# A change to a kernel

A Trainium2 kernel in Tile for eight cores. Each change is traced through the code before it is run; then its result is given, and at the end why.

## The inputs

From the reference program:

~~~python
kernel_name = 'mk_xattn_ffn_d2_seqx_r4_e722a4'
~~~

The reference program's inputs, by name, type and shape, before any split over the cores:

~~~text
x: bfloat16 [4, 512, 512]
ctx_1024: bfloat16 [4, 512, 256]
fside_BxSx2_0: bfloat16 [4, 512, 2]
L0_xattn_Wq: bfloat16 [128, 256]
L0_xattn_bq: bfloat16 [128]
L0_xattn_Wk: bfloat16 [128, 256]
L0_xattn_bk: bfloat16 [128]
L0_ffn_router_weight: bfloat16 [512]
L0_ffn_router_bias: bfloat16 [1]
L0_ffn_w1: bfloat16 [512, 2048]
L0_ffn_b1: bfloat16 [2048]
L0_ffn_w2: bfloat16 [2048, 512]
L0_ffn_b2: bfloat16 [512]
L1_xattn_Wq: bfloat16 [512, 512]
L1_xattn_Wkv: bfloat16 [256, 1024]
L1_xattn_Wout: bfloat16 [512, 512]
L1_xattn_bout: bfloat16 [512]
L1_ffn_weight: bfloat16 [512, 512]
L1_ffn_bias: bfloat16 [512]
~~~

## The kernel

This version passes the check below. Parts that the changes do not touch are left out, as marked.

~~~python
import contextlib
import numpy as np
import concourse.bass as bass
from concourse import mybir
from concourse.libnrt import PhysicalAddress, get_dma_mask_from_physical, logical_to_physical_core_id
A = mybir.AluOpType
F = mybir.ActivationFunctionType
AX = mybir.AxisListType
BF = mybir.dt.bfloat16
F32 = mybir.dt.float32
EPS = 1e-5
MAGIC = 12582912.0
GUARD = 0.97 * (60.0 * 4.0) ** 2
def input_shard_spec():
    return {
        "x": (("core_a", "core_b"), "hbm", None),
        "ctx_1024": (("core_a", "core_b"), None, None),
        "fside_BxSx2_0": (("core_a", "core_b"), None, None),
    }
def route_to_rank0(arm, rank):
    base = arm.logical - arm.logical % 8
    dst = logical_to_physical_core_id(base, arm.node_id_4, trn_type="TRN2")
    src = logical_to_physical_core_id(base + rank, arm.node_id_4, trn_type="TRN2")
    return PhysicalAddress.from_phys(dst, node_id=arm.node_id_4), get_dma_mask_from_physical(src, dst)
def kernel(tc, ins, outs):
# ... lines 26 to 34 left out
    sgn = np.tile(np.array([-1.0, 1.0]), 4)
    cst = np.zeros((128, 36), np.float32)
    cst[:, 0:16] = np.tile(f8 * sgn, 2)[None]
    cst[:, 16:32] = np.tile(f8, 2)[None]
# ... lines 39 to 43 left out
    ENG = mybir.EngineType
# ... lines 45 to 49 left out
    ):
        mmp = stack.enter_context(tc.psum_pool(name="pre", bufs=8))
        def mm_ps(dt=F32):
            return mmp.tile([128, 512] if dt == F32 else [128, 1024], dt, name="mm")
        def lg_ps():
            return lgp.tile([128, 1024], F32, name="lg")
        def vcopy(d, s):
            nc.vector.tensor_copy(d, s)
        def acopy(d, s):
            nc.scalar.copy(d, s)
        cstt = sb.tile([128, 36], F32, name="cstt")
        pos = sb.tile([128, 4, 2], BF, name="pos")
        ident = sb.tile([128, 128], BF, name="ident")
        ctx_sb = sb.tile([128, 4, 256], BF, name="ctx_sb")
        wqk = sb.tile([128, 2, 256], BF, name="wqk")
        bqk = sb.tile([128, 2], BF, name="bqk")
        x_sb = sb.tile([128, 2, 512], BF, name="x_sb")
        wkv = sb.tile([128, 2, 1024], BF, name="wkv")
        w1 = sb.tile([128, 4, 2048], BF, name="w1")
        b1r = sb.tile([16, 128], BF, name="b1r")
        bc = sb.tile([128, 4, 512], BF, name="bc")
        rb = sb.tile([128, 1], BF, name="rb")
        w2 = sb.tile([128, 16, 512], BF, name="w2")
        wq1 = sb.tile([128, 4, 512], BF, name="wq1")
        wl = sb.tile([128, 4, 512], BF, name="wl")
        wout = sb.tile([128, 4, 512], BF, name="wout")
        every = [sb.tile([128, 2, 8, 256], BF, name=f"every{t}") for t in range(2)]
        mine = [sb.tile([128, 512], BF, name=f"mine{t}") for t in range(2)]
        ov = out.rearrange("b (h t p) d -> p t (b h) d", h=2, t=2)
        with (tc.collective(replica_groups=[list(range(8))], shared_outs=[every[0][:], every[1][:]], sems=4) as cc,
              tc.manual_schedule(engines={ENG.PE, ENG.Activation, ENG.SP, ENG.DVE, ENG.Pool})):
            nc.sync.dma_start(out=ctx_sb[:], in_=ctx_in.rearrange("(k p) c -> p k c", p=128))
            nc.scalar.dma_start(out=ident[:], in_=ident_d[:, :])
            nc.sync.dma_start(out=wqk[:, 1, :], in_=ins["L0_xattn_Wk"][:, :])
            nc.scalar.dma_start(out=pos[:], in_=pos_in.rearrange("(k p) c -> p k c", p=128))
            nc.scalar.dma_start(out=cstt[:], in_=cst_d[:, :])
            nc.sync.dma_start(out=wqk[:, 0, :], in_=ins["L0_xattn_Wq"][:, :])
            nc.sync.dma_start(out=x_sb[:], in_=x_in.rearrange("(t p) d -> p t d", p=128))
            nc.scalar.preload_act_table(F.Sin)
            nc.gpsimd.dma_start(out=bqk[:, 1:2], in_=ins["L0_xattn_bk"][:].unsqueeze(1))
            nc.gpsimd.dma_start(out=bqk[:, 0:1], in_=ins["L0_xattn_bq"][:].unsqueeze(1))
            nc.sync.dma_start(out=wkv[:, :, 512:1024], in_=ins["L1_xattn_Wkv"].rearrange("(k p) c -> p k c", p=128)[:, :, 512:1024])
            nc.sync.dma_start(out=wkv[:, :, 0:512], in_=ins["L1_xattn_Wkv"].rearrange("(k p) c -> p k c", p=128)[:, :, 0:512])
            nc.gpsimd.dma_start(out=b1r[:], in_=ins["L0_ffn_b1"].rearrange("(j p) -> j p", p=128))
            nc.gpsimd.dma_start(out=rb[:], in_=ins["L0_ffn_router_bias"][:].partition_broadcast(128))
            nc.gpsimd.dma_start(out=bc[:, 3, :], in_=ins["L0_ffn_router_weight"][:].partition_broadcast(128))
            for k in range(4):
                nc.sync.dma_start(out=w1[:, k, :], in_=ins["L0_ffn_w1"][k * 128:(k + 1) * 128, :])
            nc.sync.dma_start(out=bc[:, 0, :], in_=ins["L0_ffn_b2"][:].partition_broadcast(128))
            for k in range(4):
                nc.sync.dma_start(out=w2[:, 4 * k:4 * k + 4, :], in_=ins["L0_ffn_w2"][k * 512:(k + 1) * 512, :].rearrange("(k p) c -> p k c", p=128))
            nc.sync.dma_start(out=wq1[:], in_=ins["L1_xattn_Wq"].rearrange("(k p) c -> p k c", p=128))
            nc.sync.dma_start(out=bc[:, 1, :], in_=ins["L1_xattn_bout"][:].partition_broadcast(128))
            nc.sync.dma_start(out=wl[:], in_=ins["L1_ffn_weight"].rearrange("(k p) c -> p k c", p=128))
            nc.sync.dma_start(out=wout[:], in_=ins["L1_xattn_Wout"].rearrange("(k p) c -> p k c", p=128))
            nc.sync.dma_start(out=bc[:, 2, :], in_=ins["L1_ffn_bias"][:].partition_broadcast(128))
            neghalf = sb.tile([128, 1], F32, name="neghalf")
            nc.vector.memset(neghalf[:], -0.5)
            ones_f = sb.tile([128, 128], F32, name="ones_f")
            nc.vector.memset(ones_f[:], 1.0 / (512.0 * 512.0))
            vp = sb.tile([128, 4, 32, 18], BF, name="vp")
            nc.gpsimd.memset(vp[:, :, :, 16:18], 1.0)
            kr = sb.tile([128, 2, 4, 512], BF, name="kr")
            def transpose_to(ps, srcs, o=0):
                for i, s in enumerate(srcs):
                    nc.tensor.transpose(ps[:, o + i * 128:o + (i + 1) * 128], s, ident[:])
            def ln_st(pieces, tag):
                n = len(pieces)
                st = wk.tile([128, n, 6], F32, name="st_" + tag)
                for i, s in enumerate(pieces):
                    nc.vector.bn_stats(st[:, i, :], s)
                return st, tag
            def ln_ag(st, tag):
                mv = wk.tile([128, 2], F32, name="mv_" + tag)
                rs = wk.tile([128, 1], F32, name="rs_" + tag)
                nm = wk.tile([128, 1], F32, name="nm_" + tag)
                nc.vector.bn_aggr(mv[:], st[:])
                nc.vector.tensor_scalar_add(mv[:, 1:2], mv[:, 1:2], EPS)
                nc.gpsimd.tensor_tensor(rs[:], mv[:, 1:2], neghalf[:], op=A.pow)
                return mv, rs, nm
            def ln_s(pieces, tag):
                return ln_ag(*ln_st(pieces, tag))
            def ln_f(mv, rs, nm):
                nc.vector.tensor_scalar(nm[:], mv[:, 0:1], rs[:], -1.0, op0=A.mult, op1=A.mult)
                return rs, nm
            def ln_a(pieces, tag):
                return ln_f(*ln_s(pieces, tag))
            def ln_h(src, rs, nm, h, act=True):
                nc.vector.tensor_scalar(h[:, 0:256], src[:, 0:256], rs[:], nm[:], op0=A.mult, op1=A.add)
                if act:
                    nc.scalar.activation(h[:, 256:512], src[:, 256:512], F.Identity, bias=nm[:], scale=rs[:])
                else:
                    nc.vector.tensor_scalar(h[:, 256:512], src[:, 256:512], rs[:], nm[:], op0=A.mult, op1=A.add)
            def ln_t(h, hT, act=True):
                hTf = hT.rearrange("p a b -> p (a b)")
                if not act:
                    ps = mm_ps(BF)
                    transpose_to(ps, [h[:, i * 128:(i + 1) * 128] for i in range(4)])
                    vcopy(hTf, ps[:, 0:512])
                    return
                for o in range(2):
                    ps = mm_ps(BF)
                    transpose_to(ps, [h[:, (2 * o + i) * 128:(2 * o + i + 1) * 128] for i in range(2)])
                    (acopy if o else vcopy)(hTf[:, 256 * o:256 * o + 256], ps[:, 0:256])
            def ln_b(src, rs, nm, h, hT, act=True):
                ln_h(src, rs, nm, h, act)
                ln_t(h, hT, act)
            ctxT = sb.tile([128, 2, 512], BF, name="ctxT")
            wqkT = sb.tile([128, 4, 128], BF, name="wqkT")
# ... lines 159 to 165 left out
            posf = sb.tile([128, 4, 2], F32, name="posf")
            ang = sb.tile([128, 4, 2, 16], F32, name="ang")
            kk = sb.tile([128, 4, 2, 16], F32, name="kk")
            sc = sb.tile([128, 4, 2, 16], BF, name="sc")
            scq = sb.tile([128, 2, 2, 16], BF, name="scq")
            bqkf = sb.tile([128, 2], F32, name="bqkf")
            nc.vector.tensor_copy(bqkf[:], bqk[:])
            h0 = sb.tile([128, 2, 512], BF, name="h0")
            h0T = sb.tile([128, 2, 4, 128], BF, name="h0T")
            qkT = sb.tile([128, 2, 512], BF, name="qkT")
# ... lines 176 to 196 left out
            kraw = sb.tile([128, 4, 512], BF, name="kraw")
            kro = sb.tile([128, 4, 512], BF, name="kro")
            ksw = sb.tile([128, 4, 512], BF, name="ksw")
            def kv_mm(ps, k, v):
                for j in range(2):
                    nc.tensor.matmul(ps, lhsT=ctxT[:, j, k * 128:(k + 1) * 128], rhs=wkv[:, j, 512 * v:512 * v + 512], start=j == 0, stop=j == 1)
            def v_ev(ps, k, eng):
                (vcopy if eng else acopy)(vp[:, k, :, 0:16], ps.rearrange("p (h e) -> p h e", h=32))
            def k_ev(ps, k):
                nc.scalar.copy(kraw[:, k, :], ps)
            def rope(eng, dst, sw, src, cs):
                n = src.shape[1]
                eng[0].tensor_tensor(dst, src, cs[:, 0, :].unsqueeze(1).to_broadcast([128, n, 16]), op=A.mult)
                s4 = src.rearrange("p h (a b) -> p h a b", b=2)
                w4 = sw.rearrange("p h (a b) -> p h a b", b=2)
                c4 = cs[:, 1, :].rearrange("p (a b) -> p a b", b=2)
                for b in range(2):
                    eng[1].tensor_tensor(w4[:, :, :, b], s4[:, :, :, 1 - b], c4[:, :, b].unsqueeze(1).to_broadcast([128, n, 8]), op=A.mult)
            gmax = {}
            def guard_k(k):
                gmax[k] = guard_n2(n2k[:, k:k + 1], kraw[:, k, :])
            def guard_q(t):
                gmax[4 + t] = guard_n2(n2[:, 1 + t:2 + t], qro[:, t, :])
            def k_rope_a(k):
                v = lambda a: a.rearrange("p (h e) -> p h e", h=32)
                rope((nc.vector, nc.gpsimd), v(kro[:, k, :]), v(ksw[:, k, :]), v(kraw[:, k, :]), sc[:, k])
            def k_rope_b(k):
                nc.vector.tensor_tensor(kro[:, k, :], kro[:, k, :], ksw[:, k, :], op=A.add)
            def k_T(k, eng):
                ps = mm_ps(BF)
                transpose_to(ps, [kro[:, k, c * 128:(c + 1) * 128] for c in range(4)])
                for g in range(2):
                    rows = slice(64 * g, 64 * g + 64)
                    (acopy, vcopy)[eng[g]](kr[rows, g, :, k * 128:(k + 1) * 128], ps[rows, 0:512].rearrange("p (c n) -> p c n", c=4))
            n2k = sb.tile([128, 4], F32, name="n2k")
            n2 = sb.tile([128, 3], F32, name="n2")
            n2b = sb.tile([128, 2], BF, name="n2b")
            g1 = sb.tile([1, 2], F32, name="g1")
            safe = [sb.tile([1, 1], mybir.dt.int32, name=f"safe{t}") for t in range(2)]
            def guard_n2(dst, src):
                sq = wk.tile([128, 32, 16], F32, name="sq")
                hn = wk.tile([128, 32, 1], F32, name=f"hn{len(gmax)}")
                nc.gpsimd.tensor_tensor(sq[:].rearrange("p h e -> p (h e)"), src, src, op=A.mult)
                n = 8
                while n:
                    nc.gpsimd.tensor_tensor(sq[:, :, 0:n] if n > 1 else hn[:], sq[:, :, 0:n], sq[:, :, n:2 * n], op=A.add)
                    n //= 2
                return lambda: nc.vector.tensor_reduce(dst, hn[:, :, 0], axis=AX.X, op=A.max)
            attT = sb.tile([128, 4, 512], BF, name="attT")
# ... lines 246 to 252 left out
            ats = [sb.tile([128, 512], BF, name=f"at{m}") for m in range(4)]
            nms = [wk.tile([128, 1], F32, name=f"nm{m}") for m in range(4)]
            sms = [wk.tile([128, 1], F32, name=f"sm{m}") for m in range(4)]
            xps = [None, None]
            atp = [None] * 4
            def at_max(m):
                nc.vector.tensor_reduce(nms[m][:], eps_[m], axis=AX.X, op=A.max, negate=True)
            def at_exp(m):
                nc.scalar.activation(ats[m][:], eps_[m], F.Exp, bias=nms[m][:], accum_out=sms[m][:])
            def at_rec(m):
                nc.vector.reciprocal(sms[m][:], sms[m][:])
            def at_norm(m):
                nc.vector.tensor_scalar_mul(ats[m][:], ats[m][:], sms[m][:])
            def at_T(m):
                atp[m] = mm_ps(BF)
                transpose_to(atp[m], [ats[m][:, n * 128:(n + 1) * 128] for n in range(4)])
            def at_copy(m, eng):
                (vcopy if eng else acopy)(attT[:, :, m * 128:(m + 1) * 128], atp[m][:, 0:512].rearrange("p (a b) -> p a b", a=4))
            def h0_apply(t):
                nc.gpsimd.tensor_scalar(h0[:, t, :], x_sb[:, t, :], l0[t][1][:], l0[t][2][:], op0=A.mult, op1=A.add)
            def h0_T(t, eng):
                ps = mm_ps(BF)
                transpose_to(ps, [h0[:, t, i * 128:(i + 1) * 128] for i in range(4)])
                (vcopy if eng else acopy)(h0T[:, t].rearrange("p a b -> p (a b)"), ps[:, 0:512])
            def x1_id(t):
                xps[t] = [mm_ps()[:, 0:256] for _ in range(2)]
                for hh in range(2):
                    nc.tensor.matmul(xps[t][hh], lhsT=ident[:], rhs=x_sb[:, t, 256 * hh:256 * hh + 256], start=True, stop=False, skip_group_check=True)
            def x1_mm(m, t):
                for n in range(4):
                    nc.tensor.matmul(xps[t][m // 2][:, (m % 2) * 128:(m % 2) * 128 + 128], lhsT=h0T[:, t, n, :], rhs=attT[:, n, m * 128:(m + 1) * 128],
                                     start=False, stop=n == 3, skip_group_check=True)
            def kv_new(k, v):
                ps = mm_ps()
                kv_mm(ps[:], k, v)
                return ps[:]
            b1c = sb.tile([128, 16], F32, name="b1c")
# ... lines 290 to 330 left out
            h1 = sb.tile([128, 2, 512], BF, name="h1")
            h1T = sb.tile([128, 2, 4, 128], BF, name="h1T")
            s1 = sb.tile([128, 2, 512], F32, name="s1")
            sig = sb.tile([128, 2], F32, name="sig")
            def ln1_h(t):
                rs, nm = l1[t][1], l1[t][2]
                nc.vector.tensor_scalar(h1[:, t, 0:256], xps[t][0], rs[:], nm[:], op0=A.mult, op1=A.add)
                nc.scalar.activation(h1[:, t, 256:512], xps[t][1], F.Identity, bias=nm[:], scale=rs[:])
# ... lines 339 to 355 left out
            x2 = sb.tile([128, 2, 512], F32, name="x2")
            x2b = sb.tile([128, 2, 512], BF, name="x2b")
            h2 = sb.tile([128, 2, 512], BF, name="h2")
            h2T = sb.tile([128, 2, 4, 128], BF, name="h2T")
            gT = sb.tile([128, 2, 16, 128], BF, name="gT")
            def ffn1(t, q, j0=0, j1=4):
                ps = mm_ps()
                for jj in range(j0, j1):
                    f = 4 * q + jj
                    for k in range(4):
                        nc.tensor.matmul(ps[:, jj * 128:jj * 128 + 128], lhsT=w1[:, k, f * 128:(f + 1) * 128], rhs=h1T[:, t, k, :],
                                         start=k == 0, stop=k == 3, skip_group_check=True)
                for jj in range(j0, j1):
                    f = 4 * q + jj
                    nc.scalar.activation(gT[:, t, f, :], ps[:, jj * 128:jj * 128 + 128], F.Gelu_apprx_tanh, bias=b1c[:, f:f + 1])
            hbs = [wk.tile([128, 1], F32, name=f"hb{t}") for t in range(2)]
            def router(t):
                sco = wk.tile([128, 1], F32, name="sco")
                junk = wk.tile([128, 512], BF, name="junk")
                nc.vector.scalar_tensor_tensor(junk[:], h1[:, t, :], 1.0, bc[:, 3, :], op0=A.mult, op1=A.mult, accum_out=sco[:])
                nc.vector.tensor_scalar(hbs[t][:], sco[:], rb[:], 0.5, op0=A.add, op1=A.mult)
                nc.scalar.activation(hbs[t][:], hbs[t][:], F.Tanh)
            def resid(t):
                for hh in range(2):
                    cs = slice(256 * hh, 256 * hh + 256)
                    nc.vector.tensor_tensor(s1[:, t, cs], xps[t][hh], h1[:, t, cs], op=A.add)
                nc.vector.tensor_scalar(sig[:, t:t + 1], hbs[t][:], 0.5, 0.5, op0=A.mult, op1=A.add)
                nc.vector.scalar_tensor_tensor(s1[:, t, :], bc[:, 0, :], sig[:, t:t + 1], s1[:, t, :], op0=A.mult, op1=A.add)
            ps2 = {}
            def ffn2_mm(t, hh, f0, f1):
                if f0 == 0:
                    ps2[t, hh] = mm_ps()
                cs = slice(256 * hh, 256 * hh + 256)
                for f in range(f0, f1):
                    nc.tensor.matmul(ps2[t, hh][:, 0:256], lhsT=gT[:, t, f, :], rhs=w2[:, f, cs], start=f == 0, stop=f == 15)
            def ffn2_out(t, hh):
                cs = slice(256 * hh, 256 * hh + 256)
                nc.vector.scalar_tensor_tensor(x2[:, t, cs], ps2[t, hh][:, 0:256], sig[:, t:t + 1], s1[:, t, cs], op0=A.mult, op1=A.add)
            qm = sb.tile([128, 2, 4, 4, 128], BF, name="qm")
            qro = sb.tile([128, 2, 512], BF, name="qro")
            qsw = sb.tile([128, 2, 512], BF, name="qsw")
            absum = sb.tile([128, 4], F32, name="absum")
            abs1 = sb.tile([128, 1], F32, name="abs1")
            wsc = sb.tile([128, 3], F32, name="wsc")
            wg = sb.tile([128, 4, 512], BF, name="wg")
            wn = sb.tile([128, 4, 512], BF, name="wn")
            def tern_a(k):
                nc.vector.tensor_reduce(absum[:, k:k + 1], wl[:, k, :], axis=AX.X, op=A.add, apply_absolute_value=True)
            def tern_b():
                nc.vector.tensor_reduce(abs1[:], absum[:], axis=AX.X, op=A.add)
            def tern_s():
                sc_ps = mm_ps()
                nc.tensor.matmul(sc_ps[:, 0:1], lhsT=ones_f[:], rhs=abs1[:], start=True, stop=True)
                nc.vector.tensor_scalar(wsc[:, 0:1], sc_ps[:, 0:1], -1.0, None, op0=A.mult)
                nc.vector.tensor_scalar(wsc[:, 1:2], sc_ps[:, 0:1], 1e-10, 0.5, op0=A.add, op1=A.mult)
                nc.vector.tensor_scalar(wsc[:, 2:3], sc_ps[:, 0:1], 1e-10, -0.5, op0=A.add, op1=A.mult)
            def tern_g(k):
                nc.gpsimd.tensor_scalar(wg[:, k, :], wl[:, k, :], wsc[:, 1:2], None, op0=A.is_gt)
            def tern_c(k):
                nc.vector.scalar_tensor_tensor(wn[:, k, :], wl[:, k, :], wsc[:, 2:3], wg[:, k, :], op0=A.is_lt, op1=A.subtract)
            attn = sb.tile([128, 2, 512], BF, name="attn")
            aT = sb.tile([128, 2, 4, 128], BF, name="aT")
            qps = {}
            qps = [None, None]
            def q_mm(t, c0, c1):
                if c0 == 0 or t == 0:
                    qps[t] = mm_ps()
                cs = slice(128 * c0, 128 * c1)
                for k in range(4):
                    nc.tensor.matmul(qps[t][:, cs], lhsT=h2T[:, t, k, :], rhs=wq1[:, k, cs], start=k == 0, stop=k == 3, skip_group_check=True)
            def q_rope(t, c0, c1):
                v = lambda a: a[:, 128 * c0:128 * c1].rearrange("p (h e) -> p h e", e=16)
                rope((nc.vector, nc.vector), v(qro[:, t, :]), v(qsw[:, t, :]), v(qps[t][:]), scq[:, t])
                cs = slice(128 * c0, 128 * c1)
                nc.vector.tensor_tensor(qro[:, t, cs], qro[:, t, cs], qsw[:, t, cs], op=A.add)
            def q_T(t, c):
                ps = mm_ps(BF)
                transpose_to(ps, [qro[:, t, c * 128:(c + 1) * 128]])
                if c == 0:
                    for i in range(4):
                        nc.vector.tensor_scalar_mul(qm[:, t, c, i, :], ps[:, 0:128], cstt[:, 32 + i:33 + i])
                else:
                    qT = wk.tile([128, 128], BF, name="qT")
                    vcopy(qT[:], ps[:, 0:128])
                    nc.gpsimd.tensor_tensor(qm[:, t, c], qT[:].unsqueeze(1).to_broadcast([128, 4, 128]),
                                            cstt[:, 32:36].unsqueeze(2).to_broadcast([128, 4, 128]), op=A.mult)
# ... lines 442 to 466 left out
            k_rope_a(3)
            ffn2_out(0, 0)
            ffn2_mm(0, 1, 0, 16)
            guard_k(1)
            k_rope_b(3)
            tern_a(1)
            tern_a(2)
            ffn2_out(0, 1)
            l2 = ln_s([x2[:, 0, 0:256], x2[:, 0, 256:512]], "l2")
            k_T(3, (1, 1))
            ffn1(1, 0)
            ln_f(*l2)
            ln_h(x2[:, 0, :], l2[1], l2[2], h2[:, 0, :], False)
            guard_k(2)
            ffn1(1, 1)
            tern_a(3)
            tern_b()
            ffn1(1, 2)
            ln_t(h2[:, 0, :], h2T[:, 0], False)
            ffn1(1, 3, 0, 2)
            q_mm(0, 0, 1)
            q_rope(0, 0, 1)
            ffn1(1, 3, 2, 4)
            nc.scalar.preload_act_table(F.Exp)
            stack.close()
            lgp = stack.enter_context(tc.psum_pool(name="lg", bufs=2, reuse_waits="tile"))
            mmp = stack.enter_context(tc.psum_pool(name="mm", bufs=3, reuse_waits="tile"))
            avp = stack.enter_context(tc.psum_pool(name="avp", bufs=1, reuse_waits="tile"))
            q_T(0, 0)
            q_mm(0, 1, 4)
            q_rope(0, 1, 4)
            units = [(t, c, kc) for t in range(2) for c in range(4) for kc in range(4)]
            lgs = {}
            avs = {}
            pTs = {}
            def logits(u):
                t, c, kc = units[u]
                lg = lg_ps()
                for g in range(2):
                    nc.tensor.matmul(lg[:, 512 * g:512 * g + 512], lhsT=kr[:, g, c, kc * 128:(kc + 1) * 128],
                                     rhs=qm[:, t, c, :, :].rearrange("p i n -> p (i n)"), start=True, stop=True)
                lgs[u] = lg
            def expo(u):
                pT = ptp.tile([128, 8, 128], BF, name="pT")
                nc.scalar.activation(pT[:].rearrange("p a b -> p (a b)"), lgs[u][:], F.Exp, scale=0.25)
                pTs[u] = pT
            def av_mm(u):
                t, c, kc = units[u]
                if kc == 0:
                    avs[t, c] = avp.tile([128, 8, 64], F32, name="av")
                av = avs[t, c]
                for hl in range(8):
                    nc.tensor.matmul(av[:, hl, 0:17], lhsT=pTs[u][:, hl, :], rhs=vp[:, kc, 8 * c + hl, 0:17],
                                     start=kc == 0 and hl == 0, stop=kc == 3, skip_group_check=True)
                if kc == 3:
                    rden = wk.tile([128, 8], F32, name="rden")
                    ac = attn[:, t, c * 128:(c + 1) * 128].rearrange("p (h e) -> p h e", h=8)
                    rb8 = rden[:].unsqueeze(2).to_broadcast([128, 8, 16])
                    if u == n - 1:
                        nc.vector.reciprocal(rden[:], av[:, :, 16])
                        nc.vector.tensor_tensor(ac, av[:, :, 0:16], rb8, op=A.mult)
                    else:
                        avs_ = wk.tile([128, 8, 17], F32, name="avs")
                        vcopy(avs_[:], av[:, :, 0:17])
                        nc.vector.reciprocal(rden[:], avs_[:, :, 16])
                        nc.vector.tensor_tensor(ac, avs_[:, :, 0:16], rb8, op=A.mult)
            def a_T(t, cs):
                ps = mm_ps(BF)
                transpose_to(ps, [attn[:, t, c * 128:(c + 1) * 128] for c in cs])
                vcopy(aT[:, t, cs[0]:cs[-1] + 1, :].rearrange("p a b -> p (a b)"), ps[:, 0:128 * len(cs)])
            wT = sb.tile([128, 4, 512], BF, name="wT")
            def tern_d(i):
                ps = mm_ps(BF)
                transpose_to(ps, [wn[:, o, i * 128:(i + 1) * 128] for o in range(4)])
                vcopy(wT[:, i, :], ps[:, 0:512])
            def guard_f(t):
                if t == 0:
                    nc.vector.tensor_reduce(n2[:, 0:1], n2k[:], axis=AX.X, op=A.max)
                gmax[4 + t]()
                vcopy(n2b[:, 0:1], n2[:, 0:1])
                vcopy(n2b[:, 1:2], n2[:, 1 + t:2 + t])
            def guard_g(t):
                ps = mm_ps(BF)
                for i in range(2):
                    nc.tensor.transpose(ps[0:1, i * 128:(i + 1) * 128], n2b[:, i:i + 1], ident[:])
                nc.vector.tensor_reduce(g1[:], ps[0:1, 0:256].rearrange("p (a n) -> p a n", a=2), axis=AX.X, op=A.max)
                nc.vector.tensor_tensor(g1[:, 0:1], g1[:, 0:1], g1[:, 1:2], op=A.mult)
                nc.vector.tensor_scalar(safe[t][:], g1[:, 0:1], GUARD, None, op0=A.is_le)
            oks = {}
            def guard_l(t):
                oks[t] = nc.values_load(safe[t][0:1, 0:1], min_val=0, max_val=1,
                                        skip_runtime_bounds_check_because="it is the result of a comparison, 0 or 1")
            def fallback(t):
                if t == 0:
                    lg, tp = mm_ps()[:, :], mm_ps(BF)
                else:
                    lg, tp = lg_ps()[:, 0:512], lgp.tile([128, 2048], BF, name="lg")
                with tc.If(oks[t] < 1):
                    with tc.For_i(0, 4) as c:
                        kc = w1[:, 0:2, 0:512].unsqueeze(2)
                        qc = w1[:, 2, 0:512].rearrange("p (o i n) -> p o i n", o=1, i=4)
                        vc = w1[:, 3, 0:576].rearrange("p (k o h e) -> p k o h e", k=4, o=1, h=8)
                        vcopy(kc, kr[:, :, bass.ds(c, 1), :])
                        vcopy(qc, qm[:, t, bass.ds(c, 1), :, :])
                        vcopy(vc[:, :, 0], vp[:, :, bass.ds(c * 8, 8), :])
                        ac = wk.tile([128, 1, 2, 4, 16], BF, name="fac")
                        with tc.For_i(0, 4) as i:
                            qi = wk.tile([128, 1, 128], BF, name="fqi")
                            vi = wk.tile([128, 4, 2, 1, 18], BF, name="fvi")
                            ai = wk.tile([128, 2, 1, 16], BF, name="fai")
                            vcopy(qi[:], qc[:, 0, bass.ds(i, 1), :])
                            for g in range(2):
                                vcopy(vi[:, :, g], vc[:, :, 0, bass.ds(i + 4 * g, 1), :])
                                nc.tensor.matmul(lg, lhsT=qi[64 * g:64 * g + 64, 0, :], rhs=kc[64 * g:64 * g + 64, g, 0, :], start=True, stop=True)
                                nm = wk.tile([128, 1], F32, name="fnm")
                                p = w1[:, 2, 512:1024]
                                pT = w1[:, 2, 1024:1536].rearrange("p (a b) -> p a b", a=4)
                                nc.vector.tensor_reduce(nm[:], lg, axis=AX.X, op=A.max)
                                nc.vector.tensor_scalar(nm[:], nm[:], -0.25, None, op0=A.mult)
                                nc.scalar.activation(p, lg, F.Exp, bias=nm[:], scale=0.25)
                                transpose_to(tp, [p[:, k * 128:(k + 1) * 128] for k in range(4)])
                                vcopy(pT.rearrange("p a b -> p (a b)"), tp[:, 0:512])
                                for k in range(4):
                                    nc.tensor.matmul(lg[:, 0:17], lhsT=pT[:, k, :], rhs=vi[:, k, g, 0, 0:17], start=k == 0, stop=k == 3)
                                rd = wk.tile([128, 1], F32, name="frd")
                                nc.vector.reciprocal(rd[:], lg[:, 16:17])
                                nc.vector.tensor_scalar_mul(ai[:, g, 0, :], lg[:, 0:16], rd[:])
                            vcopy(ac[:, 0, :, bass.ds(i, 1), :], ai[:])
                        vcopy(attn[:, t, bass.ds(c * 128, 128)], ac[:].rearrange("p o g i e -> p (o g i e)"))
                    transpose_to(tp, [attn[:, t, c * 128:(c + 1) * 128] for c in range(4)])
                    vcopy(aT[:, t].rearrange("p a b -> p (a b)"), tp[:, 0:512])
                    out_start(t)
            x3b = sb.tile([128, 2, 512], F32, name="x3b")
            h3 = sb.tile([128, 2, 512], BF, name="h3")
            h3T = sb.tile([128, 2, 4, 128], BF, name="h3T")
            ops = {}
            l3 = {}
            fps = {}
            def out_acc(t, lhsT, rhs, start, stop):
                for cs, ps in ops[t]:
                    nc.tensor.matmul(ps, lhsT=lhsT, rhs=rhs[:, cs], start=start, stop=stop, skip_group_check=True)
            def out_start(t):
                out_acc(t, ident[:], x2b[:, t, :], True, False)
                for c in range(3):
                    out_acc(t, aT[:, t, c, :], wout[:, c, :], False, False)
            def out_mm(t, cs):
                if t not in ops:
                    if t == 0:
                        ops[t] = [(slice(0, 512), mm_ps()[:, :])]
                    else:
                        ops[t] = [(slice(256 * hh, 256 * hh + 256), mm_ps()[:, 0:256]) for hh in range(2)]
                    out_acc(t, ident[:], x2b[:, t, :], True, False)
                for c in cs:
                    out_acc(t, aT[:, t, c, :], wout[:, c, :], False, c == 3)
            def tail_ln(t):
                st, _ = ln_st([ps for _, ps in ops[t]], "l3")
                mv = wk.tile([128, 2], F32, name="mv_l3")
                nmean = wk.tile([128, 1], F32, name="nmean")
                rs = wk.tile([128, 1], F32, name="rs_l3")
                nc.vector.bn_aggr(mv[:], st[:])
                nc.vector.tensor_scalar(nmean[:], mv[:, 0:1], -1.0, None, op0=A.mult)
                l3[t] = mv, nmean, rs
            def tail_h(t):
                mv, nmean, rs = l3[t]
                if t == 0:
                    nc.vector.tensor_scalar(h3[:, t, :], ops[t][0][1], nmean[:], None, op0=A.add)
                else:
                    nc.vector.tensor_scalar(h3[:, t, 0:256], ops[t][0][1], nmean[:], None, op0=A.add)
                    nc.scalar.activation(h3[:, t, 256:512], ops[t][1][1], F.Identity, bias=nmean[:])
                nc.vector.tensor_scalar_add(mv[:, 1:2], mv[:, 1:2], EPS)
                nc.gpsimd.tensor_tensor(rs[:], mv[:, 1:2], neghalf[:], op=A.pow)
            def tail_T(t):
                hTf = h3T[:, t].rearrange("p a b -> p (a b)")
                if t == 0:
                    ln_t(h3[:, t, :], h3T[:, t], False)
                    return
                for o in range(2):
                    ps = mm_ps(BF) if o == 0 else lgp.tile([128, 2048], BF, name="lg")
                    transpose_to(ps, [h3[:, t, (2 * o + i) * 128:(2 * o + i + 1) * 128] for i in range(2)])
                    (acopy if o else vcopy)(hTf[:, 256 * o:256 * o + 256], ps[:, 0:256])
            def x3_bias(t):
                for cs, ps in ops[t]:
                    nc.vector.tensor_tensor(x3b[:, t, cs], ps, bc[:, 2, cs], op=A.add)
                mv, nmean, rs = l3[t]
                nc.vector.tensor_tensor(rs[:], rs[:], wsc[:, 0:1], op=A.mult)
            def fin_mm(t, hh):
                ps = fps[t, hh] = mm_ps() if t == 0 else lg_ps()
                cs = slice(256 * hh, 256 * hh + 256)
                for i in range(4):
                    nc.tensor.matmul(ps[:, 0:256], lhsT=h3T[:, t, i, :], rhs=wT[:, i, cs], start=i == 0, stop=i == 3)
                nc.vector.scalar_tensor_tensor(mine[t][:, cs], ps[:, 0:256], l3[t][2][:], x3b[:, t, cs], op0=A.mult, op1=A.add)
            def gather(t):
                for arm in tc.SwitchCoreId([mybir.EngineType.Pool, mybir.EngineType.SP]):
                    rank = arm.logical % 8
                    dst, mask = route_to_rank0(arm, rank)
                    for hh in range(2):
                        cs = slice(256 * hh, 256 * hh + 256)
                        sem = cc.sems[2 * t + hh]
                        if rank:
                            cc.remote_dma(every[t][:, hh, rank, :], mine[t][:, cs], remote_sem=sem,
                                          pid=dst.pnc, routing_id=dst.rid, dma_engine_mask=mask)
                        else:
                            if hh == 0:
                                cc.wait_entry_barrier(synchronizes=[every[t][:]])
                            total = sum(bin(route_to_rank0(arm, r)[1]).count("1") for r in range(1, 8))
                            nc.sync.dma_start(out=ov[:, t, 0, cs], in_=mine[t][:, cs])
                            cc.wait_inc(sem, total, acquire=[every[t][:, hh]])
                            nc.sync.dma_start(out=ov[:, t, 1:8, cs], in_=every[t][:, hh, 1:8, :])
            def guard_kmax():
                for k in range(4):
                    gmax[k]()
            L = lambda f, *a: (lambda: f(*a))
            l2b = {}
            def ln2_a():
                l2b[1] = ln_s([x2[:, 1, 0:256], x2[:, 1, 256:512]], "l2")
            def ln2_c():
                ln_t(h2[:, 1, :], h2T[:, 1], False)
            def ln2_b():
                ln_f(*l2b[1])
                ln_h(x2[:, 1, :], l2b[1][1], l2b[1][2], h2[:, 1, :], False)
            def x2_bias(t):
                nc.gpsimd.tensor_tensor(x2b[:, t, :], x2[:, t, :], bc[:, 1, :], op=A.add)
            def tern_h(i, a):
                if a == 0:
                    tps[i] = mm_ps(BF)
                transpose_to(tps[i], [wn[:, o, i * 128:(i + 1) * 128] for o in (2 * a, 2 * a + 1)], 256 * a)
                if a == 1:
                    vcopy(wT[:, i, :], tps[i][:, 0:512])
            tps = {}
            fill = {
                0: [L(q_T, 0, 2), L(ffn2_mm, 1, 0, 8, 14)],
                1: [L(q_T, 0, 3), L(ffn2_mm, 1, 0, 14, 16), L(ffn2_out, 1, 0), L(ffn2_mm, 1, 1, 0, 4)],
                2: [L(ffn2_mm, 1, 1, 4, 10), L(tern_s)],
                3: [L(ffn2_mm, 1, 1, 10, 16), L(ffn2_out, 1, 1), L(x2_bias, 0), L(tern_g, 0)],
                4: [L(tern_g, 1), L(ln2_a)],
                5: [L(ln2_b)],
                6: [],
                7: [L(ln2_c), L(guard_k, 3)],
                8: [L(a_T, 0, [0]), L(guard_q, 0)],
                9: [L(q_mm, 1, 0, 2), L(q_rope, 1, 0, 1)],
                10: [L(q_T, 1, 0), L(q_mm, 1, 2, 4)],
                11: [L(q_rope, 1, 1, 4), L(guard_q, 1)],
                12: [L(q_T, 1, 1), L(tern_c, 0)],
                13: [L(q_T, 1, 2), L(tern_c, 1)],
                14: [L(q_T, 1, 3), L(a_T, 0, [1]), L(tern_g, 2)],
                15: [L(guard_kmax), L(tern_g, 3)],
                16: [L(guard_f, 0)],
                17: [L(a_T, 0, [2])],
                18: [L(guard_g, 0), L(a_T, 0, [3])],
                19: [L(out_mm, 0, [0, 1])],
                20: [L(out_mm, 0, [2]), L(guard_l, 0), L(tern_c, 2), L(x2_bias, 1)],
                21: [L(tern_c, 3)],
                22: [L(fallback, 0), L(out_mm, 0, [3]), L(tail_ln, 0)],
                23: [L(guard_f, 1)],
                24: [L(tail_h, 0)],
                25: [L(guard_g, 1), L(tern_h, 0, 0), L(tern_h, 0, 1)],
                26: [L(tail_T, 0), L(tern_h, 1, 0), L(tern_h, 1, 1)],
                27: [L(x3_bias, 0), L(tern_h, 2, 0), L(tern_h, 2, 1)],
                28: [L(tern_h, 3, 0), L(tern_h, 3, 1), L(guard_l, 1)],
                29: [L(a_T, 1, [0, 1, 2]), L(fin_mm, 0, 0)],
                30: [L(fin_mm, 0, 1), L(gather, 0), L(out_mm, 1, [0])],
                31: [L(out_mm, 1, [1, 2])],
            }
            n = len(units)
            logits(0)
            ffn2_mm(1, 0, 0, 8)
            logits(1)
            q_T(0, 1)
            for u in range(n):
                expo(u)
# ... lines 737 to 739 left out
                for f in fill.get(u, []):
                    f()
            a_T(1, [3])
            fallback(1)
            out_mm(1, [3])
            tail_ln(1)
            tail_h(1)
            tail_T(1)
            x3_bias(1)
            fin_mm(1, 0)
            fin_mm(1, 1)
            gather(1)
~~~

## The check

Each version is built for the chip and then run in the instruction-level simulator with its race detector on. The run must end, and the outputs must be finite and agree with the reference within bounds. A version can fail by a data race, a semaphore race, a deadlock, NaN or inf, wrong values, a read of memory that it has not written, or a refusal by the build. The simulator fills memory that was never written with NaN and refuses most reads of bytes that still belong to an earlier tile. Tile gives a tile its slot at its first write; tiles of one tag take their slots in the order in which the code first writes them, while other ready work may be reordered; a deadlock over slots is found when the kernel is built.

## Change 1, to the kernel above

~~~diff
--- before.py
+++ after.py
@@ -100,9 +100,11 @@
                 nc.sync.dma_start(out=w2[:, 4 * k:4 * k + 4, :], in_=ins["L0_ffn_w2"][k * 512:(k + 1) * 512, :].rearrange("(k p) c -> p k c", p=128))
             nc.sync.dma_start(out=wq1[:], in_=ins["L1_xattn_Wq"].rearrange("(k p) c -> p k c", p=128))
             nc.sync.dma_start(out=bc[:, 1, :], in_=ins["L1_xattn_bout"][:].partition_broadcast(128))
-            nc.sync.dma_start(out=wl[:], in_=ins["L1_ffn_weight"].rearrange("(k p) c -> p k c", p=128))
+            nc.sync.dma_start_transpose(out=wl[:], in_=ins["L1_ffn_weight"][:, :])
             nc.sync.dma_start(out=wout[:], in_=ins["L1_xattn_Wout"].rearrange("(k p) c -> p k c", p=128))
             nc.sync.dma_start(out=bc[:, 2, :], in_=ins["L1_ffn_bias"][:].partition_broadcast(128))
+            ones_b = sb.tile([128, 128], BF, name="ones_b")
+            nc.vector.memset(ones_b[:], 1.0 / 512.0)
             neghalf = sb.tile([128, 1], F32, name="neghalf")
             nc.vector.memset(neghalf[:], -0.5)
             ones_f = sb.tile([128, 128], F32, name="ones_f")
@@ -409,10 +411,20 @@
                 nc.vector.tensor_scalar(wsc[:, 0:1], sc_ps[:, 0:1], -1.0, None, op0=A.mult)
                 nc.vector.tensor_scalar(wsc[:, 1:2], sc_ps[:, 0:1], 1e-10, 0.5, op0=A.add, op1=A.mult)
                 nc.vector.tensor_scalar(wsc[:, 2:3], sc_ps[:, 0:1], 1e-10, -0.5, op0=A.add, op1=A.mult)
-            def tern_g(k):
-                nc.gpsimd.tensor_scalar(wg[:, k, :], wl[:, k, :], wsc[:, 1:2], None, op0=A.is_gt)
-            def tern_c(k):
+            def tern(k):
+                nc.vector.tensor_scalar(wg[:, k, :], wl[:, k, :], wsc[:, 1:2], None, op0=A.is_gt)
                 nc.vector.scalar_tensor_tensor(wn[:, k, :], wl[:, k, :], wsc[:, 2:3], wg[:, k, :], op0=A.is_lt, op1=A.subtract)
+            cm_ps = []
+            cms = sb.tile([128, 512], BF, name="cms")
+            def tern_m(k0, k1):
+                if k0 == 0:
+                    cm_ps.append(mm_ps())
+                for k in range(k0, k1):
+                    nc.tensor.matmul(cm_ps[0][:], lhsT=ones_b[:], rhs=wn[:, k, :], start=k == 0, stop=k == 3)
+                if k1 == 4:
+                    nc.vector.tensor_scalar(cms[:], cm_ps[0][:], wsc[:, 0:1], None, op0=A.mult)
+            def tern_w(k):
+                nc.gpsimd.scalar_tensor_tensor(wg[:, k, :], wn[:, k, :], wsc[:, 0:1], cms[:], op0=A.mult, op1=A.subtract)
             attn = sb.tile([128, 2, 512], BF, name="attn")
             aT = sb.tile([128, 2, 4, 128], BF, name="aT")
             qps = {}
@@ -486,6 +498,7 @@
             ffn1(1, 3, 0, 2)
             q_mm(0, 0, 1)
             q_rope(0, 0, 1)
+            tern_s()
             ffn1(1, 3, 2, 4)
             nc.scalar.preload_act_table(F.Exp)
             stack.close()
@@ -534,11 +547,6 @@
                 ps = mm_ps(BF)
                 transpose_to(ps, [attn[:, t, c * 128:(c + 1) * 128] for c in cs])
                 vcopy(aT[:, t, cs[0]:cs[-1] + 1, :].rearrange("p a b -> p (a b)"), ps[:, 0:128 * len(cs)])
-            wT = sb.tile([128, 4, 512], BF, name="wT")
-            def tern_d(i):
-                ps = mm_ps(BF)
-                transpose_to(ps, [wn[:, o, i * 128:(i + 1) * 128] for o in range(4)])
-                vcopy(wT[:, i, :], ps[:, 0:512])
             def guard_f(t):
                 if t == 0:
                     nc.vector.tensor_reduce(n2[:, 0:1], n2k[:], axis=AX.X, op=A.max)
@@ -606,55 +614,56 @@
                 for cs, ps in ops[t]:
                     nc.tensor.matmul(ps, lhsT=lhsT, rhs=rhs[:, cs], start=start, stop=stop, skip_group_check=True)
             def out_start(t):
-                out_acc(t, ident[:], x2b[:, t, :], True, False)
+                if t:
+                    out_acc(t, ident[:], x2b[:, t, :], True, False)
                 for c in range(3):
-                    out_acc(t, aT[:, t, c, :], wout[:, c, :], False, False)
+                    out_acc(t, aT[:, t, c, :], wout[:, c, :], t == 0 and c == 0, False)
             def out_mm(t, cs):
                 if t not in ops:
                     if t == 0:
                         ops[t] = [(slice(0, 512), mm_ps()[:, :])]
                     else:
                         ops[t] = [(slice(256 * hh, 256 * hh + 256), mm_ps()[:, 0:256]) for hh in range(2)]
-                    out_acc(t, ident[:], x2b[:, t, :], True, False)
+                        out_acc(t, ident[:], x2b[:, t, :], True, False)
                 for c in cs:
-                    out_acc(t, aT[:, t, c, :], wout[:, c, :], False, c == 3)
+                    out_acc(t, aT[:, t, c, :], wout[:, c, :], t == 0 and c == 0, c == 3)
+            def tail_x(t):
+                if t == 0:
+                    nc.vector.tensor_tensor(x3b[:, 0, :], ops[0][0][1], x2b[:, 0, :], op=A.add)
+                    vcopy(h3[:, 0, :], x3b[:, 0, :])
+                else:
+                    for cs, ps in ops[1]:
+                        acopy(h3[:, 1, cs], ps)
             def tail_ln(t):
-                st, _ = ln_st([ps for _, ps in ops[t]], "l3")
+                st, _ = ln_st([x3b[:, 0, :]] if t == 0 else [ps for _, ps in ops[t][::-1]], "l3")
                 mv = wk.tile([128, 2], F32, name="mv_l3")
-                nmean = wk.tile([128, 1], F32, name="nmean")
-                rs = wk.tile([128, 1], F32, name="rs_l3")
+                l3[t] = wk.tile([128, 1], F32, name="rs_l3")
                 nc.vector.bn_aggr(mv[:], st[:])
-                nc.vector.tensor_scalar(nmean[:], mv[:, 0:1], -1.0, None, op0=A.mult)
-                l3[t] = mv, nmean, rs
-            def tail_h(t):
-                mv, nmean, rs = l3[t]
-                if t == 0:
-                    nc.vector.tensor_scalar(h3[:, t, :], ops[t][0][1], nmean[:], None, op0=A.add)
-                else:
-                    nc.vector.tensor_scalar(h3[:, t, 0:256], ops[t][0][1], nmean[:], None, op0=A.add)
-                    nc.scalar.activation(h3[:, t, 256:512], ops[t][1][1], F.Identity, bias=nmean[:])
-                nc.vector.tensor_scalar_add(mv[:, 1:2], mv[:, 1:2], EPS)
-                nc.gpsimd.tensor_tensor(rs[:], mv[:, 1:2], neghalf[:], op=A.pow)
+                nc.gpsimd.scalar_tensor_tensor(l3[t][:], mv[:, 1:2], EPS, neghalf[:], op0=A.add, op1=A.pow)
             def tail_T(t):
                 hTf = h3T[:, t].rearrange("p a b -> p (a b)")
                 if t == 0:
                     ln_t(h3[:, t, :], h3T[:, t], False)
                     return
                 for o in range(2):
-                    ps = mm_ps(BF) if o == 0 else lgp.tile([128, 2048], BF, name="lg")
+                    ps = mm_ps(BF) if o == 0 else avp.tile([128, 1024], BF, name="av")
                     transpose_to(ps, [h3[:, t, (2 * o + i) * 128:(2 * o + i + 1) * 128] for i in range(2)])
-                    (acopy if o else vcopy)(hTf[:, 256 * o:256 * o + 256], ps[:, 0:256])
+                    acopy(hTf[:, 256 * o:256 * o + 256], ps[:, 0:256])
             def x3_bias(t):
-                for cs, ps in ops[t]:
-                    nc.vector.tensor_tensor(x3b[:, t, cs], ps, bc[:, 2, cs], op=A.add)
-                mv, nmean, rs = l3[t]
-                nc.vector.tensor_tensor(rs[:], rs[:], wsc[:, 0:1], op=A.mult)
-            def fin_mm(t, hh):
-                ps = fps[t, hh] = mm_ps() if t == 0 else lg_ps()
+                if t == 0:
+                    nc.gpsimd.tensor_tensor(x3b[:, 0, :], x3b[:, 0, :], bc[:, 2, :], op=A.add)
+                else:
+                    for cs, ps in ops[t]:
+                        nc.vector.tensor_tensor(x3b[:, t, cs], ps, bc[:, 2, cs], op=A.add)
+            def fin_mm(t, hh, i0=0, i1=4):
                 cs = slice(256 * hh, 256 * hh + 256)
-                for i in range(4):
-                    nc.tensor.matmul(ps[:, 0:256], lhsT=h3T[:, t, i, :], rhs=wT[:, i, cs], start=i == 0, stop=i == 3)
-                nc.vector.scalar_tensor_tensor(mine[t][:, cs], ps[:, 0:256], l3[t][2][:], x3b[:, t, cs], op0=A.mult, op1=A.add)
+                if i0 == 0:
+                    fps[t, hh] = mm_ps() if t == 0 else lg_ps()
+                ps = fps[t, hh]
+                for i in range(i0, i1):
+                    nc.tensor.matmul(ps[:, 0:256], lhsT=h3T[:, t, i, :], rhs=wg[:, i, cs], start=i == 0, stop=i == 3)
+                if i1 == 4:
+                    nc.vector.scalar_tensor_tensor(mine[t][:, cs], ps[:, 0:256], l3[t][:], x3b[:, t, cs], op0=A.mult, op1=A.add)
             def gather(t):
                 for arm in tc.SwitchCoreId([mybir.EngineType.Pool, mybir.EngineType.SP]):
                     rank = arm.logical % 8
@@ -686,46 +695,39 @@
                 ln_h(x2[:, 1, :], l2b[1][1], l2b[1][2], h2[:, 1, :], False)
             def x2_bias(t):
                 nc.gpsimd.tensor_tensor(x2b[:, t, :], x2[:, t, :], bc[:, 1, :], op=A.add)
-            def tern_h(i, a):
-                if a == 0:
-                    tps[i] = mm_ps(BF)
-                transpose_to(tps[i], [wn[:, o, i * 128:(i + 1) * 128] for o in (2 * a, 2 * a + 1)], 256 * a)
-                if a == 1:
-                    vcopy(wT[:, i, :], tps[i][:, 0:512])
-            tps = {}
             fill = {
-                0: [L(q_T, 0, 2), L(ffn2_mm, 1, 0, 8, 14)],
-                1: [L(q_T, 0, 3), L(ffn2_mm, 1, 0, 14, 16), L(ffn2_out, 1, 0), L(ffn2_mm, 1, 1, 0, 4)],
-                2: [L(ffn2_mm, 1, 1, 4, 10), L(tern_s)],
-                3: [L(ffn2_mm, 1, 1, 10, 16), L(ffn2_out, 1, 1), L(x2_bias, 0), L(tern_g, 0)],
-                4: [L(tern_g, 1), L(ln2_a)],
+                0: [L(q_T, 0, 2), L(ffn2_mm, 1, 0, 8, 14), L(tern, 0)],
+                1: [L(q_T, 0, 3), L(ffn2_mm, 1, 0, 14, 16), L(ffn2_out, 1, 0), L(ffn2_mm, 1, 1, 0, 4), L(tern, 1)],
+                2: [L(ffn2_mm, 1, 1, 4, 10), L(tern, 2)],
+                3: [L(ffn2_mm, 1, 1, 10, 16), L(ffn2_out, 1, 1), L(tern, 3), L(x2_bias, 0), L(guard_k, 3)],
+                4: [L(ln2_a)],
                 5: [L(ln2_b)],
                 6: [],
-                7: [L(ln2_c), L(guard_k, 3)],
+                7: [L(ln2_c)],
                 8: [L(a_T, 0, [0]), L(guard_q, 0)],
                 9: [L(q_mm, 1, 0, 2), L(q_rope, 1, 0, 1)],
-                10: [L(q_T, 1, 0), L(q_mm, 1, 2, 4)],
-                11: [L(q_rope, 1, 1, 4), L(guard_q, 1)],
-                12: [L(q_T, 1, 1), L(tern_c, 0)],
-                13: [L(q_T, 1, 2), L(tern_c, 1)],
-                14: [L(q_T, 1, 3), L(a_T, 0, [1]), L(tern_g, 2)],
-                15: [L(guard_kmax), L(tern_g, 3)],
-                16: [L(guard_f, 0)],
+                10: [L(q_mm, 1, 2, 4), L(q_T, 1, 0)],
+                11: [L(q_rope, 1, 1, 4), L(tern_m, 0, 2)],
+                12: [L(tern_m, 2, 4), L(tern_w, 0)],
+                13: [L(q_T, 1, 1), L(tern_w, 1)],
+                14: [L(q_T, 1, 2), L(a_T, 0, [1])],
+                15: [L(guard_kmax), L(q_T, 1, 3)],
+                16: [L(guard_f, 0), L(guard_q, 1), L(tern_w, 2), L(tern_w, 3)],
                 17: [L(a_T, 0, [2])],
                 18: [L(guard_g, 0), L(a_T, 0, [3])],
-                19: [L(out_mm, 0, [0, 1])],
-                20: [L(out_mm, 0, [2]), L(guard_l, 0), L(tern_c, 2), L(x2_bias, 1)],
-                21: [L(tern_c, 3)],
-                22: [L(fallback, 0), L(out_mm, 0, [3]), L(tail_ln, 0)],
+                19: [L(out_mm, 0, [0])],
+                20: [L(out_mm, 0, [1]), L(guard_l, 0), L(x2_bias, 1)],
+                21: [L(out_mm, 0, [2])],
+                22: [L(fallback, 0), L(out_mm, 0, [3]), L(tail_x, 0), L(tail_ln, 0), L(x3_bias, 0)],
                 23: [L(guard_f, 1)],
-                24: [L(tail_h, 0)],
-                25: [L(guard_g, 1), L(tern_h, 0, 0), L(tern_h, 0, 1)],
-                26: [L(tail_T, 0), L(tern_h, 1, 0), L(tern_h, 1, 1)],
-                27: [L(x3_bias, 0), L(tern_h, 2, 0), L(tern_h, 2, 1)],
-                28: [L(tern_h, 3, 0), L(tern_h, 3, 1), L(guard_l, 1)],
-                29: [L(a_T, 1, [0, 1, 2]), L(fin_mm, 0, 0)],
-                30: [L(fin_mm, 0, 1), L(gather, 0), L(out_mm, 1, [0])],
-                31: [L(out_mm, 1, [1, 2])],
+                24: [L(tail_T, 0)],
+                25: [L(guard_g, 1)],
+                26: [L(fin_mm, 0, 0)],
+                27: [L(fin_mm, 0, 1), L(a_T, 1, [0, 1])],
+                28: [L(guard_l, 1), L(gather, 0)],
+                29: [L(out_mm, 1, [0])],
+                30: [L(out_mm, 1, [1]), L(a_T, 1, [2])],
+                31: [L(out_mm, 1, [2])],
             }
             n = len(units)
             logits(0)
@@ -742,10 +744,11 @@
             a_T(1, [3])
             fallback(1)
             out_mm(1, [3])
+            tail_x(1)
             tail_ln(1)
-            tail_h(1)
             tail_T(1)
             x3_bias(1)
-            fin_mm(1, 0)
-            fin_mm(1, 1)
+            for i in range(0, 4, 2):
+                fin_mm(1, 0, i, i + 2)
+                fin_mm(1, 1, i, i + 2)
             gather(1)
~~~

### Trace

1. Hunks in order.
   - H1: `wl` is loaded by `nc.sync.dma_start_transpose`; `ones_b` [128,128] BF is set to 1/512.
   - H2: `tern_g`/`tern_c` become `tern(k)` on DVE; new `cm_ps`, `cms` [128,512] BF, `tern_m` (one "mm" PSUM tile) and `tern_w` (Pool, rewrites `wg`).
   - H3: `tern_s()` moves before `stack.close()`, so its bank comes from pool "pre".
   - H4: `wT` and `tern_d` go.
   - H5: `out_start`/`out_mm` drop the identity matmul for t=0; new `tail_x`; `tail_h` goes; `l3[t]` is one tile; `tail_T(1)` uses tag "av"; `x3_bias(0)` goes to Pool; `fin_mm` takes `i0,i1` and reads `wg`.
   - H6: `tern_h`/`tps` go, and `fill` is reordered.
   - H7: the tail calls `tail_x(1)` and interleaves the two `fin_mm` halves.

2. Is the transposed load legal and in the needed layout? The source is [512,512], the destination [128,4,512], 2-byte (`sync` loaded it into a BF tile before, and the Trainium skill's DMA page allows casts only from GpSimd). That page requires HWDGE, an SBUF destination, a 2-byte type and partitions in multiples of 16; all hold. The 3-D output gives `wl[p,k,c] = W[c,128k+p]` if the transposed rows split as k blocks of 128. Old `wT[:, i, o*128+p]` came from `wn[p,o,i*128+..]`, which is the same map. The printed lines do not show how the builder takes a 3-D output, so a small doubt stays. This is the only transposing DMA printed, so no second stream meets it. `gather` sends depend on `mine`, hence on `wg`, hence on `wl`, so a core's own sends follow its transpose.

3. Is the scale still right? `tern_a` sums |wl| over all entries, and `ones_f` is 1/(512·512); transposition leaves the total unchanged. `tern_a(0)` is in lines left out. `tern_b` is traced before `ffn1(1, 2)`, and `tern_s` after `q_rope(0, 0, 1)`, so `abs1` is written first.

4. Does the algebra hold? `wn = (wl < -thr) - (wl > thr)`, the negated ternary, and `wsc[:,0]` is minus the scale, so `wn*wsc0` is the effective weight. `tern_m` with `ones_b` gives the mean of `wn` over 4·128 = 512 inputs in every partition, and `cms` multiplies it by `wsc0`. `tern_w` leaves weight minus column mean. Then Σ h_i(W_io − mean_o) = Σ (h_i − mean h)W_io, so the removed `nmean` subtraction is replaced. `x3_bias` no longer multiplies by `wsc0`, which is now inside `wg`: once, not twice. 1/512 is exact in BF; rounding `wg`, `cms` and the uncentred `h3` to BF costs a relative 2^-9 or so per element, comparable to other BF operands here.

5. `wg` is used twice. `tern(k)` writes it at u=0..3 and reads it in the next DVE line; `tern_w(k)` overwrites it on Pool at u=12, 13, 16, 16. `tern_w` reads `cms`, written at u=12 by `tern_m(2,4)` just before `tern_w(0)` in the same list. `fin_mm(0,0)` reads all four at u=26. Every pair is a tracked tile dependency, closed.

6. `tern_m` in PSUM: k=0 starts at u=11, k=3 stops at u=12, in its own 2 KiB tile. A `first_mm` from another group clears only its own bank, so the open group survives the logits between.

7. Slots of "mm" (3). At u=9..11 `qps[1]` holds one and `q_T(1,0)` another; the final `q_rope(1,1,4)` read precedes `tern_m(0,2)`, which takes one. `q_T(1,1)` at u=13 follows `cms`. At u=19 `ops[0]` takes one, and `fallback(0)` at u=22 takes two: three in all, with `guard_g(0)` and `a_T(0,[3])` read out at u=18. From u=29 `ops[1]` holds two; `a_T(1,[2])`, `a_T(1,[3])` and `tail_T(1)` o=0 use the third in turn, each read out before the next. `fallback(1)` uses "lg". No wait points at a later instruction.

8. Tag "av" has one slot. [128,8,64] F32 is 2048 bytes per partition; [128,1024] BF is also 2048. At `tail_T(1)` the last `av` has been read, since `attn` of c=3 feeds `a_T(1,[3])`. `av_mm`'s call sites are left out; the printed body reads columns 0 to 16 of all eight heads of `av` at kc=3.

9. Accumulation for t=0: `out_mm(0,[0])` at u=19 has start true, then [1], [2], [3] at u=20, 21, 22. If the guard fails, `out_start(0)` restarts at c=0 and stops after c=2, leaving c=3 to the line outside. `tail_x(0)` adds `x2b[:,0]`, written at u=3. For t=1 the identity is still first in both routines, so x2b is counted once.

10. Tail of t=0: `tail_x` writes `x3b` and `h3`; `tail_ln(0)` takes statistics of `x3b`; then Pool adds the bias in place. The bias write must wait for `bn_stats` and `vcopy`, a tracked write-after-read. `l3[0]` is rs, written by Pool as (var+EPS)^-0.5, all operands fp32 SBUF, so GpSimd's lack of PSUM access is respected. Could Pool refuse `scalar_tensor_tensor`? The Trainium skill does not say; the scalar forms and `pow` separately appear on Pool already. A residual risk.

11. Tail of t=1: ACT copies bank 0 while DVE statistics start at bank 1 because of `[::-1]`; then both swap, and `x3_bias` reads again. The Trainium skill's PSUM page makes two readers of one bank a collision, but these are same-tile accesses, which Tile's bank tracking orders between engines.

12. `fin_mm(1,0,0,2)`, `(1,1,0,2)`, `(1,0,2,4)`, `(1,1,2,4)`: two `lg` tiles of two banks each, two slots, start at i=0 and stop at i=3. The fallback's two `lg` tiles are finished before this in trace order.

13. Moved guards: `guard_k(3)` at u=3 precedes `guard_kmax` at 15; its `kraw` was evacuated before `k_rope_a(3)` could read it. `guard_q(1)` at u=16 sets `gmax[5]`, called at 23; the length then is 5, so `hn5` is still distinct if `guard_k(0)` lies in the lines left out. `q_T(1,0)` at u=10 precedes unit 16, `q_T(1,1)` at 13 unit 20, `q_T(1,3)` at 15 unit 28. `a_T(1,[0,1])` at u=27 follows units up to 23, and `a_T(1,[2])` at u=30 follows unit 27.

14. Leftover names: `tail_h`, `tern_h`, `tern_g`, `tern_c`, `wT` and `tps` have no printed caller left. SBUF shrinks: 4 KiB of `wT` goes, 1.25 KiB comes.

15. No fault was followed to a failure. The riskiest new access is the in-place rewrite of `wg` by `tern_w`, closed by the dependency on `tern(k)` and by `fin_mm` at u=26. What remains is builder acceptance of the 3-D transpose and the Pool `scalar_tensor_tensor`. The forecast is a pass.

Verdict before the run: it passes the check (chance of passing: 82 in 100).

### Result

The version was refused by the build.

~~~text
ValueError: I-1133: Engine Pool is invalid for TensorScalarPtr instruction. Must be DVE. A scalar_tensor_tensor runs only on the Vector engine (DVE), and the compiler refuses the program. Use nc.vector.scalar_tensor_tensor
~~~

## Trying a fix

The message says that a `scalar_tensor_tensor`, built as `TensorScalarPtr`, may run only on DVE, and names Pool as the refused engine. Steps 10 and 15 left this open as a risk. The change adds two such calls on `nc.gpsimd`: one in `tern_w`, first traced at u=12, and one in `tail_ln`, first traced at u=22. The message names no line, so the first is likely the one reported, and mending it alone would leave the second. A repair has to supply legal engines for both. `tern_w` can move whole to DVE, since its operands are SBUF tiles. In `tail_ln` the `pow` stays on Pool in the `tensor_tensor` form that `ln_ag` already uses, and the EPS addition becomes a DVE `tensor_scalar_add` before it.

~~~diff
--- before.py
+++ after.py
@@ -425,5 +425,5 @@
                     nc.vector.tensor_scalar(cms[:], cm_ps[0][:], wsc[:, 0:1], None, op0=A.mult)
             def tern_w(k):
-                nc.gpsimd.scalar_tensor_tensor(wg[:, k, :], wn[:, k, :], wsc[:, 0:1], cms[:], op0=A.mult, op1=A.subtract)
+                nc.vector.scalar_tensor_tensor(wg[:, k, :], wn[:, k, :], wsc[:, 0:1], cms[:], op0=A.mult, op1=A.subtract)
             attn = sb.tile([128, 2, 512], BF, name="attn")
             aT = sb.tile([128, 2, 4, 128], BF, name="aT")
@@ -640,5 +640,6 @@
                 l3[t] = wk.tile([128, 1], F32, name="rs_l3")
                 nc.vector.bn_aggr(mv[:], st[:])
-                nc.gpsimd.scalar_tensor_tensor(l3[t][:], mv[:, 1:2], EPS, neghalf[:], op0=A.add, op1=A.pow)
+                nc.vector.tensor_scalar_add(mv[:, 1:2], mv[:, 1:2], EPS)
+                nc.gpsimd.tensor_tensor(l3[t][:], mv[:, 1:2], neghalf[:], op=A.pow)
             def tail_T(t):
                 hTf = h3T[:, t].rearrange("p a b -> p (a b)")
~~~

No printed `scalar_tensor_tensor` remains on Pool, and the replacement forms all stand in the version that passed. The arithmetic is unchanged, and no tile or PSUM slot is added. On DVE, `tern_w` follows the write of `cms` in trace order, so no cycle of waits arises. What remains is a fault that the refusal hid: the layout of the transposed load, its meeting with the remote writes of `gather`, or the reused "av" slot. These weigh modestly against a pass. Chance of passing: 80 in 100.

The patched version failed with a data race.

~~~text
   bass_rust.RaceCondition: Serialization hazard on a cycle of cores: each core sends the next a remote DMA, all can be in flight at once, and on each core one crossbar transpose can be in flight together with the DMA that arrives and the one it sends.
   core 0 > core 1: I-129 (complete once core 1's semaphore $255 >= 4); core 1's transpose I-159 (complete once core 1's semaphore $119 >= 48)
   core 1 > core 0: I-129 (complete once core 0's semaphore $255 >= 4); core 0's transpose I-159 (complete once core 0's semaphore $119 >= 48)
~~~

### A second try, on top of the first

The engine refusal is gone, and a hazard that it hid now shows. On cores 0 and 1 the transpose I-159 can be in flight while remote DMA I-129 goes both ways, which closes a cycle. The only printed crossbar transpose is the new load of `wl`. `gather` sends only to rank 0, so the pair of I-129 is likely the collective's own entry traffic; step 2 weighed only a core's sends to rank 0. The Trainium skill's page on debugging hangs requires a core's transposes and its remote writes to be kept apart. No printed wait covers both I-129 DMAs, so the repair supplies the layout without the crossbar: the plain load returns, TensorE transposes `wn` after all four `tern` calls, and the result replaces `wl`, which `tern_m` and `tern_w` then read.

~~~diff
--- before.py
+++ after.py
@@ -101,5 +101,5 @@
             nc.sync.dma_start(out=wq1[:], in_=ins["L1_xattn_Wq"].rearrange("(k p) c -> p k c", p=128))
             nc.sync.dma_start(out=bc[:, 1, :], in_=ins["L1_xattn_bout"][:].partition_broadcast(128))
-            nc.sync.dma_start_transpose(out=wl[:], in_=ins["L1_ffn_weight"][:, :])
+            nc.sync.dma_start(out=wl[:], in_=ins["L1_ffn_weight"].rearrange("(k p) c -> p k c", p=128))
             nc.sync.dma_start(out=wout[:], in_=ins["L1_xattn_Wout"].rearrange("(k p) c -> p k c", p=128))
             nc.sync.dma_start(out=bc[:, 2, :], in_=ins["L1_ffn_bias"][:].partition_broadcast(128))
@@ -421,9 +421,13 @@
                     cm_ps.append(mm_ps())
                 for k in range(k0, k1):
-                    nc.tensor.matmul(cm_ps[0][:], lhsT=ones_b[:], rhs=wn[:, k, :], start=k == 0, stop=k == 3)
+                    nc.tensor.matmul(cm_ps[0][:], lhsT=ones_b[:], rhs=wl[:, k, :], start=k == 0, stop=k == 3)
                 if k1 == 4:
                     nc.vector.tensor_scalar(cms[:], cm_ps[0][:], wsc[:, 0:1], None, op0=A.mult)
             def tern_w(k):
-                nc.vector.scalar_tensor_tensor(wg[:, k, :], wn[:, k, :], wsc[:, 0:1], cms[:], op0=A.mult, op1=A.subtract)
+                nc.vector.scalar_tensor_tensor(wg[:, k, :], wl[:, k, :], wsc[:, 0:1], cms[:], op0=A.mult, op1=A.subtract)
+            def tern_h(i):
+                ps = mm_ps(BF)
+                transpose_to(ps, [wn[:, o, i * 128:(i + 1) * 128] for o in range(4)])
+                vcopy(wl[:, i, :], ps[:, 0:512])
             attn = sb.tile([128, 2, 512], BF, name="attn")
             aT = sb.tile([128, 2, 4, 128], BF, name="aT")
@@ -702,7 +706,7 @@
                 2: [L(ffn2_mm, 1, 1, 4, 10), L(tern, 2)],
                 3: [L(ffn2_mm, 1, 1, 10, 16), L(ffn2_out, 1, 1), L(tern, 3), L(x2_bias, 0), L(guard_k, 3)],
-                4: [L(ln2_a)],
-                5: [L(ln2_b)],
-                6: [],
+                4: [L(ln2_a), L(tern_h, 0)],
+                5: [L(ln2_b), L(tern_h, 1)],
+                6: [L(tern_h, 2), L(tern_h, 3)],
                 7: [L(ln2_c)],
                 8: [L(a_T, 0, [0]), L(guard_q, 0)],
~~~

With no crossbar transpose left in the printed lines, the reported cycle cannot form. `wn` is complete at u=3, the four TensorE transposes run at u=4 to 6, and `tern_m` starts at u=11. Each transpose borrows one "mm" slot and is copied out at once, while no other printed tile holds one. Reusing `wl` adds no SBUF. The map `wT[p,i,c]` matches the passing version. A numeric or slot fault elsewhere in the change remains possible. Chance of passing: 83 in 100.

The patched version passed the check.

The run confirms that both faults are gone: no Pool `scalar_tensor_tensor` and no crossbar load remain. The patched version was not run on a chip. It cures them but takes back the transposing load: four groups of four TensorE transposes, each group with one copy, return (the try's "four TensorE transposes" are these groups), and `tern_w` leaves Pool. The centring of the weights stays. That I-129 is entry traffic was inferred, not shown. Ordering the load against that traffic would be another place to mend.

## Why change 1 failed

An instruction must exist on the engine that issues it; this rule comes from the first message. Before the change every printed `scalar_tensor_tensor` was issued from `nc.vector`, and `tail_h` split its add and `pow` between DVE and Pool.

The refusal hid a second fault. Remote traffic that can close a cycle of cores must not be in flight together with a crossbar transpose on each of them. A wait on data that a core sends itself does not cover traffic that arrives, or that its collective sends. Before the change `wl` came by a plain DMA and the transposing was done on TensorE, so the printed lines put no crossbar transpose beside the collective.

On a chip. The build refuses this version, so no program exists and nothing reaches a chip.

The trace in hindsight. Step 10 went wrong. It kept the Pool call as a residual risk because the scalar forms and `pow` "separately appear on Pool already". Legality of two simpler instructions was taken as evidence for a fused one. It asked this only of `tail_ln`; step 5 traced `tern_w(k)` on Pool for its dependencies and never for its engine. Step 15 did list the Pool call as open, yet forecast a pass.

Step 2 went wrong too. "so a core's own sends follow its transpose" covers only the sends of `gather`. It did not ask whether remote writes that arrive, or other traffic of the open collective, could meet the transpose. The code gave a hint: `tc.collective` is opened before the first load. Step 15 doubted only whether the builder would take the 3-D output; the second run stopped on the transpose's timing. The patched version does not use that load, so its run did not check the layout by values.

Step 13 holds: `guard_kmax` calls `gmax[0]`, so `guard_k(0)` must lie in the lines left out, and `gmax` has five entries when `guard_q(1)` runs.

To carry over. When a change issues a fused instruction from an engine that the kernel never used for it, check that this instruction exists on that engine; its two operations being legal there separately proves nothing. `scalar_tensor_tensor` belongs on DVE only. When a change adds a crossbar transpose to a kernel with a collective, check it against all remote traffic that the core sends or receives, not only against the core's own data sends.
